# A change to a kernel

A Trainium2 kernel in Tile for eight cores. Each change is traced through the code before it is run; then its result is given, and at the end why.

## The inputs

From the reference program:

~~~python
kernel_name = 'mk_sandwich_d1_jaxref_r4_a9d572'
~~~

The reference program's inputs, by name, type and shape, before any split over the cores:

~~~text
L0_attn_x: bfloat16 [4, 512, 512]
L0_attn_W_xproj: bfloat16 [96, 512]
L0_attn_W_dt: bfloat16 [512, 64]
L0_attn_b_dt: bfloat16 [512]
L0_attn_A_log: bfloat16 [512, 16]
L0_attn_D_param: bfloat16 [512]
L0_ffn_router_w: bfloat16 [32, 512]
L0_ffn_e_bias: bfloat16 [32]
L0_ffn_W_gate: bfloat16 [32, 512, 256]
L0_ffn_W_up: bfloat16 [32, 512, 256]
L0_ffn_W_down: bfloat16 [32, 256, 512]
L0_ffn_shared_gate: bfloat16 [512, 512]
L0_ffn_shared_up: bfloat16 [512, 512]
L0_ffn_shared_down: bfloat16 [512, 512]
~~~

## The kernel

This version passes the check below. Lines that stand in the diff are not repeated here, as marked.

~~~python
import contextlib
import ml_dtypes
import numpy as np
from concourse import bass, mybir
from concourse.replica_groups import (
    PhysicalAddress,
    get_dma_mask_from_physical,
    logical_to_physical_core_id,
)
BF = mybir.dt.bfloat16
F32 = mybir.dt.float32
OP = mybir.AluOpType
AF = mybir.ActivationFunctionType
AX = mybir.AxisListType
ALL = ("core_a", "core_b", "hbm")
GROUPS = [list(range(8))]
CAP = 80
def input_shard_spec():
    return {
        "L0_attn_x": (("core_a", "core_b"), None, None),
        "L0_attn_W_dt": ("hbm", None),
        "L0_attn_b_dt": ("hbm",),
        "L0_attn_A_log": ("hbm", None),
        "L0_ffn_W_gate": (ALL, None, None),
        "L0_ffn_W_up": (ALL, None, None),
        "L0_ffn_W_down": (ALL, None, None),
    }
def rank_phys(arm, r):
    return logical_to_physical_core_id(arm.logical - arm.logical % 8 + r, arm.node_id_4)
def peer(arm, r):
    ph = rank_phys(arm, r)
    pa = PhysicalAddress.from_phys(ph, node_id=arm.node_id_4)
    return dict(
        pid=pa.pnc,
        routing_id=pa.rid,
        dma_engine_mask=get_dma_mask_from_physical(arm.pa.phys, ph),
    )
def engines_of(arm, src, dst):
    return bin(get_dma_mask_from_physical(rank_phys(arm, src), rank_phys(arm, dst))).count("1")
def const_bf():
    c = np.zeros((128, 704), np.float32)
    i = np.arange(128)
    c[:, 0:128] = np.eye(128)
    c[:, 128:256] = i[:, None] < i[None, :]
    c[:, 256:384] = 1.0
    c[:, 384:704] = np.repeat(np.arange(80), 4)[None, :]
# ... lines 47 to 54 stand in the diff
    return c
def kernel(tc, ins, outs):
    nc = tc.nc
    POOL = mybir.EngineType.Pool
    x = ins["L0_attn_x"]
    out = outs[0][:].rearrange("b t d -> (b t) d")
    pid_v = nc.vector.partition_id()
    half_v = pid_v % 2
    tile_v = (pid_v // 2) * 4 + half_v
    with contextlib.ExitStack() as st:
        cp = st.enter_context(tc.sbuf_pool(name="const", bufs=1))
        wk = st.enter_context(tc.sbuf_pool(name="work", bufs=2))
        pp = st.enter_context(tc.psum_pool(name="ps", bufs=1))
        dp = st.enter_context(tc.tile_pool(name="dr", bufs=1, space=bass.MemoryType.DRAM))
        est = contextlib.ExitStack()
        ep = est.enter_context(tc.sbuf_pool(name="early", bufs=1))
        def ps(shape, dt=F32, name="g"):
            return pp.tile(shape, dt, tag="g", bufs=6, name=name)
        def yb(shape, name):
            return pp.tile(shape, F32, tag="y", bufs=2, name=name)
        LNEXP, SILU = "natural_log_exp_and_others", "silu_and_others"
        nc.scalar.preload_act_table_set(LNEXP)
        xs = ep.tile([128, 4, 512], BF, name="xs")
        cbt = nc.inline_tensor(const_bf(), name="cbt")
        cft = nc.inline_tensor(const_f32(), name="cft")
        cb = cp.tile([128, 704], BF, name="cb")
        cf = cp.tile([128, 610], F32, name="cf")
        wxp = ep.tile([96, 512], BF, name="wxp")
        wdt = ep.tile([128, 2, 64], BF, name="wdt")
        wdtT = ep.tile([65, 256], BF, name="wdtT")
        alog = ep.tile([128, 2, 16], BF, name="alog")
        dpar = ep.tile([128, 512], BF, name="dpar")
        rw = ep.tile([32, 512], BF, name="rw")
        ebias = cp.tile([128, 32], BF, name="ebias")
        SY = nc.sync
        SY.dma_start(out=xs[:, 0, :], in_=x[0, 0:128, :])
        SY.dma_start(out=xs[:, 1, :], in_=x[0, 128:256, :])
        SY.dma_start(out=wxp[:], in_=ins["L0_attn_W_xproj"][:, :])
        SY.dma_start(out=cb[:], in_=cbt[:])
        SY.dma_start(out=wdt[:], in_=ins["L0_attn_W_dt"][:].rearrange("(b p) r -> p b r", p=128))
        SY.dma_start(out=wdtT[64:65, :], in_=ins["L0_attn_b_dt"][:].unsqueeze(0))
        SY.dma_start(out=alog[:], in_=ins["L0_attn_A_log"][:].rearrange("(b p) n -> p b n", p=128))
        SY.dma_start(out=xs[:, 2, :], in_=x[0, 256:384, :])
        SY.dma_start(out=xs[:, 3, :], in_=x[0, 384:512, :])
        SY.dma_start(out=cf[:], in_=cft[:])
# ... lines 100 to 106 stand in the diff
        def weight_prep():
            pt = ps([128, 4, 96], BF)
            for k in range(4):
                nc.tensor.transpose(pt[:, k, :], wxp[:, k * 128 : (k + 1) * 128], ident[0:96, 0:96])
            nc.vector.tensor_copy(wxpT[:], pt[:])
            pt = ps([64, 2, 128], BF)
            for b in range(2):
                nc.tensor.transpose(pt[:, b, :], wdt[:, b, :], ident)
            nc.vector.tensor_copy(wdtT[0:64, :], pt[:].rearrange("p b d -> p (b d)"))
            nc.scalar.activation(aneg[:], alog[:], AF.Exp)
            nc.gpsimd.tensor_scalar(aneg[:], aneg[:], -1.0, None, OP.mult)
        wxpT = ep.tile([128, 4, 96], BF, name="wxpT")
        aneg = ep.tile([128, 2, 16], F32, name="aneg")
        mv = cp.tile([128, 4, 2], F32, name="mv")
        rs0 = cp.tile([128, 4], F32, name="rs0")
        ln0 = cp.tile([128, 4], F32, name="ln0")
        nm0 = cp.tile([128, 4], F32, name="nm0")
        xn = ep.tile([128, 4, 512], BF, name="xn")
        BC = [ep.tile([128, 2, 16, 256], BF, name=f"BC{s}") for s in range(2)]
        delta = [ep.tile([128, 2, 256], F32, name=f"delta{s}") for s in range(2)]
# ... lines 127 to 147 stand in the diff
            for k in range(4):
                nc.tensor.matmul(xd[:], wxpT[:, k, :], xnT[:, k, :], start=(k == 0), stop=(k == 3))
            bcT = ep.tile([96, 256], BF, name=f"bcT{s}")
            nc.vector.tensor_copy(bcT[64:96, :], xd[64:96, :])
            draw = ep.tile([65, 256], BF, name=f"draw{s}")
            nc.gpsimd.memset(draw[64:65, :], 1.0)
# ... lines 154 to 184 stand in the diff
        rwT = cp.tile([128, 4, 32], BF, name="rwT")
        pt = ps([128, 4, 32], BF)
# ... lines 187 to 229 stand in the diff
                    cnt[0] += 1
                    for i in range(4):
# ... lines 232 to 242 stand in the diff
                    for i in range(4):
# ... lines 244 to 249 stand in the diff
        RA = [cp.tile([128, 8, 64], BF, name=f"RA{j}") for j in range(2)]
        r1 = yD
        x2h = cp.tile([128, 2, 512], BF, name="x2h")
        x2l = cp.tile([128, 2, 512], BF, name="x2l")
        hT = cp.tile([128, 4, 256], BF, name="hT")
        lT = cp.tile([128, 4, 256], BF, name="lT")
        nm1 = cp.tile([128, 2], F32, name="nm1")
        pay = cp.tile([128, 2, 64], BF, name="pay")
        wgt = cp.tile([128, 2, 32], BF, name="wgt")
        def exchange(j, yps):
            ysb = cp.tile([128, 2, 256], BF, name=f"ysb{j}")
            nc.scalar.copy(ysb[:], yps[:])
            with tc.collective(replica_groups=GROUPS, shared_outs=[yc[j][:]], sems=1, alternate_barrier_sems=True, stream="e1") as cc:
                (sm,) = cc.sems
                for arm in tc.SwitchCoreId([POOL], n=256):
                    me = arm.logical % 8
                    hf = me % 2
                    cc.remote_dma(yc[j][:, hf, :], ysb[:, 1 - hf, :], remote_sem=sm, **peer(arm, me ^ 1))
                    cc.remote_dma(yc[j][:, hf, :], ysb[:, hf, :], remote_sem=sm, **peer(arm, me))
                    cc.wait_inc(sm, engines_of(arm, me, me) + engines_of(arm, me ^ 1, me), acquire=[yc[j][:]])
        def front(j, after_logits=None, after_pos=None):
            def t1x(name, w=1, dt=F32):
                return cp.tile([128, w], dt, name=f"{name}{j}")
            mv1, mv2 = t1x("mv1", 2), t1x("mv2", 2)
            rs1, rs2, nm2, lt = t1x("rs1"), t1x("rs2"), t1x("nm2"), t1x("lt")
            nc.vector.tensor_tensor(yD[:, j, :], yD[:, j, :], yc[j][:].rearrange("p a d -> p (a d)"), OP.add)
            bs = wk.tile([128, 6], F32, name="bs")
            nc.vector.bn_stats(bs[:], yD[:, j, :])
            nc.vector.bn_aggr(mv1[:], bs[:])
            rstd_of(rs1[:], mv1[:, 1:2], lt[:])
            nc.vector.scalar_tensor_tensor(r1[:, j, :], yD[:, j, :], rs1[:], xo[:, j, :], OP.mult, OP.add)
            bs = wk.tile([128, 6], F32, name="bs")
            nc.vector.bn_stats(bs[:], r1[:, j, :])
            nc.vector.bn_aggr(mv2[:], bs[:])
            rstd_of(rs2[:], mv2[:, 1:2], lt[:])
            nc.vector.scalar_tensor_tensor(nm2[:], mv2[:, 0:1], -1.0, rs2[:], OP.mult, OP.mult)
            x2f = wk.tile([128, 512], F32, tag="f512", bufs=1, name="x2f")
            nc.vector.tensor_scalar(x2h[:, j, :], r1[:, j, :], rs2[:], nm2[:], OP.mult, OP.add)
            nc.scalar.activation(x2f[:], r1[:, j, :], AF.Identity, bias=nm2[:], scale=rs2[:])
            nc.vector.tensor_tensor(x2l[:, j, :], x2f[:], x2h[:, j, :], OP.subtract)
            nc.vector.scalar_tensor_tensor(nm1[:, j : j + 1], mv1[:, 0:1], -1.0, rs1[:], OP.mult, OP.mult)
            with tc.collective(replica_groups=GROUPS, shared_outs=[XA[j][:]], sems=1, stream="xa") as cc:
                (sm,) = cc.sems
                inc = cc.remote_dma_broadcast_einops(XA[j][:], x2h[:, j, :], remote_sem=sm, repeat="R p f -> S p R f")
                cc.wait_inc(sm, inc, acquire=[XA[j][:]])
            jt = slice(j * 128, (j + 1) * 128)
            for src, dst in ((x2h, hT), (x2l, lT)):
                pt = ps([128, 4, 128], BF)
                for k in range(4):
                    nc.tensor.transpose(pt[:, k, :], src[:, j, k * 128 : (k + 1) * 128], ident)
                nc.scalar.copy(dst[:, :, jt], pt[:])
            lg = ps([128, 32])
            for k in range(4):
                nc.tensor.matmul(lg[:], hT[:, k, jt], rwT[:, k, :], start=(k == 0), stop=False)
            for k in range(4):
                nc.tensor.matmul(lg[:], lT[:, k, jt], rwT[:, k, :], start=False, stop=(k == 3))
            sco, sc = t1x("sco", 32), t1x("sc", 32)
            sco_i = nc.scalar.activation(sco[:], lg[:], AF.Exp, scale=-1.0)
            if after_logits is not None:
                after_logits(sco_i)
            nc.vector.tensor_scalar(sco[:], sco[:], 1.0, None, OP.add)
            nc.vector.reciprocal(sco[:], sco[:])
            nc.vector.tensor_tensor(sc[:], sco[:], ebias[:], OP.add)
            scg = sc[:].rearrange("p (g e) -> p g e", e=4)
            M = cp.tile([128, 8, 2], F32, name=f"M{j}")
            N = cp.tile([128, 8, 2], F32, name=f"N{j}")
            t1, t2, t3 = t1x("t1", 8), t1x("t2", 8), t1x("t3", 8)
            nc.vector.tensor_tensor(M[:], scg[:, :, 0:2], scg[:, :, 2:4], OP.max)
            nc.vector.tensor_tensor(N[:], scg[:, :, 0:2], scg[:, :, 2:4], OP.min)
            nc.vector.tensor_tensor(t1[:], M[:, :, 0], M[:, :, 1], OP.max)
            nc.vector.tensor_tensor(t2[:], M[:, :, 0], M[:, :, 1], OP.min)
            nc.vector.tensor_tensor(t3[:], N[:, :, 0], N[:, :, 1], OP.max)
            nc.vector.tensor_tensor(t2[:], t2[:], t3[:], OP.max)
            nc.vector.tensor_tensor(t1[:], t1[:], t2[:], OP.add)
            g8, e8, msk = t1x("g8", 8), t1x("e8", 8), t1x("msk", 32)
            mk, wun, wsum, big = t1x("mk", 32, BF), t1x("wun", 32), t1x("wsum"), t1x("big", 32)
            nc.vector.max(g8[:], t1[:])
            nc.vector.scalar_tensor_tensor(msk[:].rearrange("p (g e) -> p g e", e=4), t1[:].unsqueeze(2).to_broadcast([128, 8, 4]), g8[:, 2:3], scg, OP.is_ge, OP.mult)
            nc.vector.tensor_tensor(msk[:], msk[:], cf[:, 2:34], OP.add)
            nc.vector.max(e8[:], msk[:])
            nc.vector.tensor_scalar(mk[:], msk[:], e8[:, 3:4], None, OP.is_ge)
            pos = ps([128, 2, 32])
            nc.tensor.matmul(pos[:, 0, :], tri, mk[:], start=True, stop=True)
            nc.tensor.matmul(pos[:, 1, :], ones, mk[:], start=True, stop=True)
            if after_pos is not None:
                after_pos()
            nc.vector.tensor_scalar(big[:], mk[:], -1000.0, 1000.0, OP.mult, OP.add)
            nc.vector.tensor_tensor(pay[:, j, 0:32], pos[:, 0, :], big[:], OP.add)
            nc.vector.tensor_copy(pay[:, j, 32:64], pos[:, 1, :])
            with tc.collective(replica_groups=GROUPS, shared_outs=[RA[j][:]], sems=1, stream="ra") as cc:
                (sm,) = cc.sems
                inc = cc.remote_dma_broadcast_einops(RA[j][:], pay[:, j, :], remote_sem=sm, repeat="R p f -> S p R f")
                cc.wait_inc(sm, inc, acquire=[RA[j][:]])
            nc.vector.scalar_tensor_tensor(wun[:], msk[:], e8[:, 3:4], sco[:], OP.is_ge, OP.mult, accum_out=wsum[:])
            nc.vector.tensor_scalar(wsum[:], wsum[:], 1e-20, None, OP.add)
            nc.vector.reciprocal(wsum[:], wsum[:])
            nc.vector.tensor_scalar(wgt[:, j, :], wun[:], wsum[:], 2.5, OP.mult, OP.mult)
        wg = cp.tile([128, 4, 4, 256], BF, name="wg")
        wu = cp.tile([128, 4, 4, 256], BF, name="wu")
# ... lines 349 to 364 stand in the diff
        yps0 = scan(0)
# ... lines 366 to 394 stand in the diff
        for j in range(2):
            nc.vector.tensor_copy(totw[:, :, :, j, :], RA[j][:, :, bass.ds(pid_v * 4 + 32, 4)].rearrange("p (b h) e -> p e b h", h=2))
        totwf = totw[:].rearrange("p e b j h -> p (e b j h)")
        nc.vector.tensor_tensor_scan(pin[:].rearrange("p e t -> p (e t)"), cf[:, 34:98], totwf, 0.0, OP.mult, OP.add)
        nc.vector.tensor_tensor(pin[:].rearrange("p e t -> p (e t)"), pin[:].rearrange("p e t -> p (e t)"), totwf, OP.subtract)
        pg = cp.tile([128, 2, 4, 2, 4], BF, name="pg")
        S = lp.tile([128, 2, 8, CAP, 4], BF, name="S")
        pinv = pin[:].rearrange("p e (b j h) -> p j b h e", j=2, h=2)
        for j in range(2):
# ... lines 404 to 466 stand in the diff
                for ib in range(2):
                    for k in range(4):
# ... lines 469 to 498 stand in the diff
            lt3 = cp.tile([128, 1], F32, name=f"lt3{j}")
            fin = cp.tile([128, 512], BF, name=f"fin{j}")
            bs = wk.tile([128, 6], F32, name="bs")
            nc.vector.bn_stats(bs[:], po[j][:])
            nc.vector.bn_aggr(mv3[:], bs[:])
            rstd_of(rs3[:], mv3[:, 1:2], lt3[:])
            nc.vector.scalar_tensor_tensor(nm3[:], mv3[:, 0:1], -1.0, rs3[:], OP.mult, OP.mult)
            nc.vector.tensor_tensor(nm3[:], nm3[:], nm1[:, j : j + 1], OP.add)
            ff = wk.tile([128, 512], F32, tag="f512", bufs=1, name="ff")
            for q in range(2):
                qs = slice(q * 256, (q + 1) * 256)
                nc.scalar.activation(ff[:, qs], po[j][:, qs], AF.Identity, bias=nm3[:], scale=rs3[:])
                nc.vector.tensor_tensor(fin[:, qs], ff[:, qs], r1[:, j, qs], OP.add)
            with tc.collective(replica_groups=GROUPS, shared_outs=[XA[j][:]], sems=2, alternate_barrier_sems=True, stream=f"gt{j}") as cc:
                for arm in tc.SwitchCoreId([POOL], n=256):
                    me = arm.logical % 8
                    if me == 0:
                        cc.wait_entry_barrier(synchronizes=[XA[j][:]])
                        cc.wait_inc(cc.sems[0], sum(engines_of(arm, r, 0) for r in range(1, 4)), acquire=[XA[j][:, 1:4, :]])
                        cc.wait_inc(cc.sems[1], sum(engines_of(arm, r, 0) for r in range(4, 8)), acquire=[XA[j][:, 4:8, :]])
                    else:
                        cc.remote_dma(XA[j][:, me, :], fin[:], remote_sem=cc.sems[me // 4], **peer(arm, 0))
            nc.sync.dma_start(out=ov[:, j, 0, 0], in_=fin[:])
            nc.sync.dma_start(out=ov[:, j, 0, 1], in_=XA[j][:, 1, :])
            nc.scalar.dma_start(out=ov[:, j, 1], in_=XA[j][:, 2:4, :])
            nc.sync.dma_start(out=ov[:, j, 2], in_=XA[j][:, 4:6, :])
            nc.scalar.dma_start(out=ov[:, j, 3], in_=XA[j][:, 6:8, :])
~~~

## The check

Each version is built for the chip and then run in the instruction-level simulator with its race detector on. The run must end, and the outputs must be finite and agree with the reference within bounds. A version can fail by a data race, a semaphore race, a deadlock, NaN or inf, wrong values, a read of memory that it has not written, or a refusal by the build. The simulator fills memory that was never written with NaN and refuses most reads of bytes that still belong to an earlier tile. Tile gives a tile its slot at its first write; tiles of one tag take their slots in the order in which the code first writes them, while other ready work may be reordered; a deadlock over slots is found when the kernel is built.

## Change 1, to the kernel above

~~~diff
--- before.py
+++ after.py
@@ -47,8 +47,9 @@
     return c.astype(ml_dtypes.bfloat16)
 def const_f32():
     c = np.zeros((128, 34 + 64 + 512), np.float32)
-    c[:, 0] = np.arange(128)
-    c[:, 1] = 1e-5
+    p = np.arange(128)
+    c[:, 0] = p % 64
+    c[:, 1] = np.where(p % 32 < 16, 64 + p % 32, -1)
     c[:, 2:34] = -(np.arange(32) + 1) * 1e-30
     c[:, 34:98] = np.arange(64) % 16 != 0
     c[:, 98:610] = np.arange(512) % 16 != 0
@@ -100,7 +101,7 @@
         epst = cp.tile([128, 1], F32, name="epst")
         nc.vector.memset(epst[:], 1e-5)
         ident, tri, ones, iota = cb[:, 0:128], cb[:, 128:256], cb[:, 256:384], cb[:, 384:704]
-        slotp, eps = cf[:, 0:1], epst[:]
+        slotab, slotc, eps = cf[:, 0:1], cf[:, 1:2], epst[:]
         def rstd_of(dst, var, tmp):
             nc.scalar.activation(tmp, var, AF.Ln, bias=eps)
             nc.scalar.activation(dst, tmp, AF.Exp, scale=-0.5)
@@ -127,21 +128,23 @@
         u = [ep.tile([128, 2, 256], BF, name=f"u{s}") for s in range(2)]
         last_bc = [None]
         Bfirst = []
-        def pre(s):
+        def pre(s, weights=None):
             for t in (2 * s, 2 * s + 1):
                 bs = wk.tile([128, 6], F32, name="bs")
                 nc.vector.bn_stats(bs[:], xs[:, t, :])
                 nc.vector.bn_aggr(mv[:, t, :], bs[:])
             tt = slice(2 * s, 2 * s + 2)
             rstd_of(rs0[:, tt], mv[:, tt, 1], ln0[:, tt])
+            if weights is not None:
+                weights()
             nc.vector.scalar_tensor_tensor(nm0[:, tt], mv[:, tt, 0], -1.0, rs0[:, tt], OP.mult, OP.mult)
             for t in (2 * s, 2 * s + 1):
                 nc.vector.tensor_scalar(xn[:, t, :], xs[:, t, :], rs0[:, t : t + 1], nm0[:, t : t + 1], OP.mult, OP.add)
             xnT = ep.tile([128, 4, 256], BF, name=f"xnT{s}")
             for kk in range(2):
                 pt = ps([128, 2, 256], BF)
-                for k in range(2):
-                    for t in range(2):
+                for t in range(2):
+                    for k in range(2):
                         nc.tensor.transpose(pt[:, k, t * 128 : (t + 1) * 128], xn[:, 2 * s + t, (2 * kk + k) * 128 : (2 * kk + k + 1) * 128], ident)
                 (nc.vector.tensor_copy if kk else nc.scalar.copy)(xnT[:, 2 * kk : 2 * kk + 2, :], pt[:])
             xd = ps([96, 256])
@@ -154,31 +157,35 @@
             nc.scalar.copy(draw[0:64, :], xd[0:64, :])
             bcd = dp.tile([32, 256], BF, name=f"bcd{s}")
             nc.sync.dma_start(out=bcd[:], in_=bcT[64:96, :])
-            if s == 0:
-                for hf in range(2):
-                    bp = ps([128, 2, 256])
-                    for i in range(2):
-                        n = 2 * hf + i
-                        nc.tensor.matmul(bp[:, i, :], ident[64:96, 64 + n : 65 + n].to_broadcast([32, 128]), bcT[64:96, :], start=True, stop=True)
-                    Bfirst.append(bp)
-            for g, w in (((1, 0), (0, 1), (2, 0), (1, 1), (3, 0), (2, 1), (3, 1), (0, 0)) if s == 0 else [(g, w) for g in range(4) for w in range(2)]):
-                if True:
-                    last_bc[0] = nc.sync.dma_start(
-                        out=BC[s][:, w, 4 * g : 4 * g + 4, :].rearrange("p n l -> p (n l)"),
-                        in_=bcd[16 * w + 4 * g : 16 * w + 4 * g + 4, :].rearrange("n l -> (n l)").unsqueeze(0).to_broadcast([128, 1024]),
-                    )
+            for g, w in ((1, 0), (0, 1), (2, 0), (1, 1), (3, 0), (2, 1), (3, 1), (0, 0)) if s == 0 else [(g, w) for g in range(4) for w in range(2)]:
+                last_bc[0] = nc.sync.dma_start(
+                    out=BC[s][:, w, 4 * g : 4 * g + 4, :].rearrange("p n l -> p (n l)"),
+                    in_=bcd[16 * w + 4 * g : 16 * w + 4 * g + 4, :].rearrange("n l -> (n l)").unsqueeze(0).to_broadcast([128, 1024]),
+                )
             z = ps([128, 2, 256])
+            na = ep.tile([128, 2, 256], F32, name="na")
             for b in range(2):
                 nc.tensor.matmul(z[:, b, :], wdtT[:, b * 128 : (b + 1) * 128], draw[:], start=True, stop=True)
-            na = ep.tile([128, 2, 256], F32, name="na")
-            nc.scalar.activation(na[:], z[:], AF.Abs)
-            nc.scalar.activation(na[:], na[:], AF.Exp, scale=-1.0)
-            nc.scalar.activation(na[:], na[:], AF.Ln, bias=1.0)
-            nc.vector.scalar_tensor_tensor(delta[s][:], z[:], 0.0, na[:], OP.max, OP.add)
-            nc.vector.tensor_tensor(u[s][:], delta[s][:], xnT[:, bass.ds(half_v * 2, 2), :], OP.mult)
-        weight_prep()
-        pre(0)
-        pre(1)
+                if s == 0 and b == 0:
+                    for hf in range(2):
+                        bp = ps([128, 2, 256])
+                        for i in range(2):
+                            n = 2 * hf + i
+                            nc.tensor.matmul(bp[:, i, :], ident[64:96, 64 + n : 65 + n].to_broadcast([32, 128]), bcT[64:96, :], start=True, stop=True)
+                        Bfirst.append(bp)
+            def softplus(b):
+                nc.scalar.activation(na[:, b, :], z[:, b, :], AF.Abs)
+                nc.scalar.activation(na[:, b, :], na[:, b, :], AF.Exp, scale=-1.0)
+                nc.scalar.activation(na[:, b, :], na[:, b, :], AF.Ln, bias=1.0)
+                nc.vector.scalar_tensor_tensor(delta[s][:, b, :], z[:, b, :], 0.0, na[:, b, :], OP.max, OP.add)
+                nc.vector.tensor_tensor(u[s][:, b : b + 1, :], delta[s][:, b : b + 1, :], xnT[:, bass.ds(half_v * 2 + b, 1), :], OP.mult)
+            softplus(0)
+            return softplus
+        with tc.manual_schedule(engines={mybir.EngineType.PE, mybir.EngineType.Activation, mybir.EngineType.DVE}):
+            sp0 = pre(0, weight_prep)
+            dbx0 = ep.tile([128, 4, 256], BF, name="dbx", bufs=3)
+            for hf in range(2):
+                nc.vector.tensor_tensor(dbx0[:, 2 * hf : 2 * hf + 2, :], u[0][:, 0:1, :].to_broadcast([128, 2, 256]), Bfirst[hf][:], OP.mult)
         SY.dma_start(out=dpar[:], in_=ins["L0_attn_D_param"][:].unsqueeze(0).to_broadcast([128, 512]))
         SY.dma_start(out=rw[:], in_=ins["L0_ffn_router_w"][:, :])
         SY.dma_start(out=ebias[:], in_=ins["L0_ffn_e_bias"][:].unsqueeze(0).to_broadcast([128, 32]))
@@ -187,43 +194,38 @@
         for k in range(4):
             nc.tensor.transpose(pt[:, k, :], rw[:, k * 128 : (k + 1) * 128], ident[0:32, 0:32])
         nc.scalar.copy(rwT[:], pt[:])
+        def own_tokens():
+            for j in range(2):
+                own = bass.ds(half_v + 2 * j, 1)
+                nc.vector.tensor_copy(rso[:, j : j + 1], rs0[:, own])
+                nc.vector.tensor_copy(nmo[:, j : j + 1], nm0[:, own])
+                nc.vector.tensor_copy(xo[:, j, :].unsqueeze(1), xs[:, own, :])
+                nc.scalar.activation(yD[:, j, :], xo[:, j, :], AF.Identity, bias=nmo[:, j : j + 1], scale=rso[:, j : j + 1])
+                nc.gpsimd.tensor_tensor(yD[:, j, :], yD[:, j, :], dpar[:], OP.mult)
         xo = cp.tile([128, 2, 512], F32, name="xo")
         yD = cp.tile([128, 2, 512], F32, name="yD")
         rso = cp.tile([128, 2], F32, name="rso")
         nmo = cp.tile([128, 2], F32, name="nmo")
-        for j in range(2):
-            own = bass.ds(half_v + 2 * j, 1)
-            nc.vector.tensor_copy(rso[:, j : j + 1], rs0[:, own])
-            nc.vector.tensor_copy(nmo[:, j : j + 1], nm0[:, own])
-            nc.vector.tensor_copy(xo[:, j, :].unsqueeze(1), xs[:, own, :])
-            nc.scalar.activation(yD[:, j, :], xo[:, j, :], AF.Identity, bias=nmo[:, j : j + 1], scale=rso[:, j : j + 1])
-            nc.gpsimd.tensor_tensor(yD[:, j, :], yD[:, j, :], dpar[:], OP.mult)
         zero = cp.tile([128, 512], BF, name="zero")
         nc.gpsimd.memset(zero[:], 0.0)
-        carry = ep.tile([128, 2, 16, 1], BF, name="carry")
         NDA = 3
         dAt = [ep.tile([128, 4, 256], F32, name=f"dAt{i}") for i in range(NDA)]
         for t_ in dAt:
             nc.gpsimd.memset(t_[:, :, 0:1], 0.0)
         dA0 = ep.tile([128, 2, 16], F32, name="dA0")
         cnt = [0]
-        ON_POOL = {(0, 0, 3), (0, 1, 1), (0, 1, 3), (1, 0, 1), (1, 0, 3), (1, 1, 1)}
+        ON_POOL = {(0, 0, 3), (0, 1, 2), (1, 0, 1), (1, 0, 3), (1, 1, 1), (1, 1, 3)}
+        dcar = ep.tile([128, 2, 16, 1], F32, name="dcar")
         def scan(s):
             yps = yb([128, 2, 256], f"yps{s}")
             nc.tensor.matmul(yps[:].rearrange("p a d -> p (a d)"), zero[:, 0:128], zero[:], start=True, stop=False, skip_group_check=True)
-            if s == 1:
-                for b in range(2):
-                    nc.gpsimd.tensor_scalar(dA0[:, b, :], aneg[:, b, :], delta[1][:, b, 0:1], None, OP.mult)
-                nc.scalar.activation(dA0[:], dA0[:], AF.Exp)
-                nc.gpsimd.tensor_tensor(dA0[:], dA0[:], carry[:].rearrange("p b n o -> p b (n o)"), OP.mult)
             for b in range(2):
                 for g in range(4):
                     gs = slice(4 * g, 4 * g + 4)
-                    dbx = ep.tile([128, 4, 256], BF, name="dbx", bufs=3)
                     if (s, b, g) == (0, 0, 0):
-                        for hf in range(2):
-                            nc.vector.tensor_tensor(dbx[:, 2 * hf : 2 * hf + 2, :], u[s][:, b : b + 1, :].to_broadcast([128, 2, 256]), Bfirst[hf][:], OP.mult)
+                        dbx = dbx0
                     else:
+                        dbx = ep.tile([128, 4, 256], BF, name="dbx", bufs=3)
                         eng = nc.gpsimd if (s, b, g) in ON_POOL else nc.vector
                         eng.tensor_tensor(dbx[:], u[s][:, b : b + 1, :].to_broadcast([128, 4, 256]), BC[s][:, 0, gs, :], OP.mult)
                     dA = dAt[cnt[0] % NDA]
@@ -232,11 +234,13 @@
                         n = 4 * g + i
                         nc.scalar.activation(dA[:, i, 1:256], delta[s][:, b, 1:256], AF.Exp, scale=aneg[:, b, n : n + 1])
                     if s == 1:
-                        nc.gpsimd.tensor_tensor(dbx[:, :, 0:1], dbx[:, :, 0:1], dA0[:, b, gs].unsqueeze(2), OP.add)
+                        nc.vector.tensor_tensor(dbx[:, :, 0:1], dbx[:, :, 0:1], dcar[:, b, gs, :], OP.add)
                     h = ep.tile([128, 4, 256], BF, name="hh", bufs=4)
-                    nc.vector.tensor_tensor_scan(h[:].rearrange("p n l -> p (n l)"), dA[:].rearrange("p n l -> p (n l)"), dbx[:].rearrange("p n l -> p (n l)"), 0.0, OP.mult, OP.add)
+                    step = 4 if s == 0 else 2
+                    for i in range(0, 4, step):
+                        nc.vector.tensor_tensor_scan(*[v[:, i : i + step, :].rearrange("p n l -> p (n l)") for v in (h, dA, dbx)], 0.0, OP.mult, OP.add)
                     if s == 0:
-                        nc.gpsimd.tensor_copy(carry[:, b, gs, :], h[:, :, 255:256])
+                        nc.vector.tensor_tensor(dcar[:, b, gs, :], h[:, :, 255:256], dA0[:, b, gs].unsqueeze(2), OP.mult)
                     hc = ep.tile([128, 4, 256], BF, name="hc", bufs=3)
                     eng = nc.vector if (s, b, g) == (1, 1, 3) else nc.gpsimd
                     eng.tensor_tensor(hc[:], h[:], BC[s][:, 1, gs, :], OP.mult)
@@ -244,6 +248,10 @@
                         last = b == 1 and g == 3 and i == 3
                         for t in range(2):
                             nc.tensor.matmul(yps[:, t, b * 128 : (b + 1) * 128], hc[:, i, t * 128 : (t + 1) * 128], ident, start=False, stop=last, skip_group_check=True)
+                    if (s, b, g) == (0, 0, 0):
+                        second_half()
+                    if s * 8 + b * 4 + g >= 3:
+                        ffn_piece()
             return yps
         yc = [cp.tile([128, 2, 256], BF, name=f"yc{j}") for j in range(2)]
         XA = [cp.tile([128, 8, 512], BF, name=f"XA{j}") for j in range(2)]
@@ -349,16 +357,28 @@
         wd = cp.tile([128, 4, 2, 512], BF, name="wd")
         shT = [cp.tile([128, 4, 512], BF, name="sh" + nm) for nm in ("gate", "up", "down")]
         sgT, suT, sdT = shT
-        def load_ffn():
+        pieces = []
+        for w, nm in enumerate(("gate", "up", "down")):
+            raw = wk.tile([128, 4, 512], BF, name="shraw", bufs=3)
+            pieces += [(w, raw, k) for k in range(4)]
+        def ffn_piece():
+            if pieces:
+                w, raw, k = pieces.pop(0)
+                pt = ps([128, 512], BF)
+                for b in range(4):
+                    nc.tensor.transpose(pt[:, b * 128 : (b + 1) * 128], raw[:, b, k * 128 : (k + 1) * 128], ident)
+                nc.scalar.copy(shT[w][:, k, :], pt[:])
+        def second_half():
+            sp0(1)
+            sp1 = pre(1)
+            sp1(1)
+            for b in range(2):
+                nc.gpsimd.tensor_scalar(dA0[:, b, :], aneg[:, b, :], delta[1][:, b, 0:1], None, OP.mult)
+            nc.scalar.activation(dA0[:], dA0[:], AF.Exp)
+            own_tokens()
             with tc.issue_after(last_bc[0].ins):
-                for tr, nm in zip(shT, ("gate", "up", "down")):
-                    raw = wk.tile([128, 4, 512], BF, name="shraw", bufs=3)
-                    nc.sync.dma_start(out=raw[:], in_=ins["L0_ffn_shared_" + nm][:].rearrange("(b p) d -> p b d", p=128))
-                    for k in range(4):
-                        pt = ps([128, 512], BF)
-                        for b in range(4):
-                            nc.tensor.transpose(pt[:, b * 128 : (b + 1) * 128], raw[:, b, k * 128 : (k + 1) * 128], ident)
-                        nc.scalar.copy(tr[:, k, :], pt[:])
+                for w, nm in enumerate(("gate", "up", "down")):
+                    nc.sync.dma_start(out=pieces[4 * w][1][:], in_=ins["L0_ffn_shared_" + nm][:].rearrange("(b p) d -> p b d", p=128))
                 nc.sync.dma_start(out=wg[:], in_=ins["L0_ffn_W_gate"][:].rearrange("e (k p) i -> p e k i", p=128))
                 nc.sync.dma_start(out=wu[:], in_=ins["L0_ffn_W_up"][:].rearrange("e (k p) i -> p e k i", p=128))
                 nc.sync.dma_start(out=wd[:], in_=ins["L0_ffn_W_down"][:].rearrange("e (k p) d -> p e k d", p=128))
@@ -366,29 +386,29 @@
         exchange(0, yps0)
         front(0)
         yps1 = scan(1)
-        load_ffn()
         exchange(1, yps1)
         est.close()
         lp = st.enter_context(tc.sbuf_pool(name="late", bufs=1))
         HsT = lp.tile([128, 4, 256], BF, name="HsT")
-        def shared(ib):
+        hold = []
+        def shared_mm(ib):
             gu = ps([128, 2, 256])
             for w, sT in enumerate((sgT, suT)):
                 for k in range(4):
                     nc.tensor.matmul(gu[:, w, :], sT[:, k, ib * 128 : (ib + 1) * 128], hT[:, k, :], start=(k == 0), stop=(k == 3))
             sg = wk.tile([128, 256], F32, name="sg")
             nc.scalar.activation(sg[:], gu[:, 0, :], AF.Silu)
+            return ib, sg, gu
+        def shared_mul(ib, sg, gu):
             nc.vector.tensor_tensor(HsT[:, ib, :], sg[:], gu[:, 1, :], OP.mult)
         def after_logits(ins_):
             with tc.issue_after(ins_.ins):
                 nc.scalar.preload_act_table_set(SILU)
-            shared(0)
-            shared(1)
+            hold.append(shared_mm(0))
         def after_pos():
-            shared(2)
-            shared(3)
+            hold.append(shared_mm(1))
         PE = mybir.EngineType.PE
-        late = st.enter_context(tc.manual_schedule(engines={PE}))
+        late = st.enter_context(tc.manual_schedule(engines={PE, mybir.EngineType.DVE}))
         front(1, after_logits, after_pos)
         totw = cp.tile([128, 4, 4, 2, 2], F32, name="totw")
         pin = cp.tile([128, 4, 16], F32, name="pin")
@@ -404,63 +424,68 @@
             nc.vector.tensor_tensor(pg[:, j], RA[j][:, :, bass.ds(pid_v * 4, 4)].rearrange("p (b h) e -> p b h e", h=2), pinv[:, j], OP.add)
         for j in range(2):
             for q in range(4):
-                s_ins = nc.vector.tensor_tensor(
+                nc.vector.tensor_tensor(
                     S[:, j, 2 * q : 2 * q + 2],
                     pg[:, j, q].unsqueeze(2).to_broadcast([128, 2, CAP, 4]),
                     iota.rearrange("p (s e) -> p s e", e=4).unsqueeze(1).to_broadcast([128, 2, CAP, 4]),
                     OP.is_equal,
                 )
-                if j == 0 and q == 3:
-                    mid_s = s_ins
+                if j == 0:
+                    shared_mul(*hold[q]) if q < 2 else None
+        def to_slots(src, name):
+            pt = ps([32, 2, 128], BF)
+            for j in range(2):
+                nc.tensor.transpose(pt[:, j, :], src[j], ident)
+            sT = lp.tile([32, 256], BF, name=name + "T")
+            nc.scalar.copy(sT[:], pt[:].rearrange("p j t -> p (j t)"))
+            sd = dp.tile([4, 8, 256], BF, name=name + "d")
+            nc.sync.dma_start(out=sd[:].rearrange("e r t -> r e t"), in_=sT[:])
+            dst = lp.tile([128, 3, 8, 256], BF, name=name)
+            for ch, rows in ((0, 64), (1, 64), (2, 32)):
+                for q in range(128 // rows):
+                    e = q + 2 * ch if ch < 2 else q
+                    nc.sync.dma_start(
+                        out=dst[q * rows : (q + 1) * rows, ch].rearrange("p r t -> p (r t)"),
+                        in_=sd[e : e + 1].rearrange("e r t -> e (r t)").to_broadcast([rows, 2048]),
+                    )
+            return dst
+        WB = to_slots([wgt[:, j, :] for j in range(2)], "WB")
         tota = lp.tile([128, 32, 4, 2, 2], F32, name="tota")
         pall = lp.tile([128, 32, 16], F32, name="pall")
         for j in range(2):
             nc.scalar.copy(tota[:, :, :, j, :], RA[j][:, :, 32:64].rearrange("p (b h) e -> p e b h", h=2))
         totaf = tota[:].rearrange("p e b j h -> p (e b j h)")
-        ST = []
-        pwd = dp.tile([64, 256], BF, name="pwd")
-        pwT = lp.tile([64, 256], BF, name="pwT")
-        with tc.issue_after(mid_s.ins):
-            nc.vector.tensor_tensor_scan(pall[:].rearrange("p e t -> p (e t)"), cf[:, 98:610], totaf, 0.0, OP.mult, OP.add)
-            pws = []
-            for j in range(2):
-                off = cp.tile([128, 32], F32, name=f"off{j}")
-                tv = bass.ds(tile_v + 2 * j, 1)
-                nc.vector.tensor_tensor(off[:].unsqueeze(2), pall[:, :, tv], tota[:].rearrange("p e b j h -> p e (b j h)")[:, :, tv], OP.subtract)
-                pw = cp.tile([128, 64], BF, name=f"pw{j}")
-                nc.vector.tensor_tensor(pw[:, 0:32], pay[:, j, 0:32], off[:], OP.add)
-                nc.gpsimd.tensor_copy(pw[:, 32:64], wgt[:, j, :])
-                pws.append(pw)
+        nc.vector.tensor_tensor_scan(pall[:].rearrange("p e t -> p (e t)"), cf[:, 98:610], totaf, 0.0, OP.mult, OP.add)
+        pws = []
+        for j in range(2):
+            off = cp.tile([128, 32], F32, name=f"off{j}")
+            tv = bass.ds(tile_v + 2 * j, 1)
+            nc.vector.tensor_tensor(off[:].unsqueeze(2), pall[:, :, tv], tota[:].rearrange("p e b j h -> p e (b j h)")[:, :, tv], OP.subtract)
+            pw = cp.tile([128, 32], BF, name=f"pw{j}")
+            nc.vector.tensor_tensor(pw[:], pay[:, j, 0:32], off[:], OP.add)
+            pws.append(pw[:])
         XT = lp.tile([128, 4, 4, CAP], BF, name="XT")
         xps = [ps([128, CAP, 4]) for _ in range(4)]
         def disp(t):
             j, r = t // 8, t % 8
             for k in range(4):
                 nc.tensor.matmul(xps[k][:], XA[j][:, r, k * 128 : (k + 1) * 128], S[:, j, r], start=(t == 0), stop=(t == 15))
-        for t in range(10):
+        for t in range(9):
             disp(t)
-        pt = ps([64, 2, 128], BF)
-        for j in range(2):
-            nc.tensor.transpose(pt[:, j, :], pws[j][:], ident)
-        for t in range(10, 16):
+        ST = to_slots(pws, "ST")
+        for t in range(9, 16):
             disp(t)
-        nc.scalar.copy(pwT[:], pt[:].rearrange("p j t -> p (j t)"))
-        nc.sync.dma_start(out=pwd[:], in_=pwT[:])
-        for j in range(2):
-            S_ = lp.tile([CAP, 32, 128], BF, name=f"ST{j}")
-            W_ = lp.tile([CAP, 32, 128], BF, name=f"WB{j}")
-            nc.sync.dma_start(out=S_[:], in_=pwd[0:32, j * 128 : (j + 1) * 128].unsqueeze(0).to_broadcast([CAP, 32, 128]))
-            nc.sync.dma_start(out=W_[:], in_=pwd[32:64, j * 128 : (j + 1) * 128].unsqueeze(0).to_broadcast([CAP, 32, 128]))
-            ST.append((S_, W_))
         for k in range(4):
             (nc.vector.tensor_copy if k % 2 else nc.scalar.copy)(XT[:, k, :, :], xps[k][:].rearrange("p s e -> p e s"))
+        for ib in (2, 3):
+            hold.append(shared_mm(ib))
+        for e_ in hold[2:]:
+            shared_mul(*e_)
         po = [yb([128, 512], f"po{j}") for j in range(2)]
-        for j in range(2):
-            for ib in range(4):
-                nc.tensor.matmul(po[j][:], HsT[:, ib, j * 128 : (j + 1) * 128], sdT[:, ib, :], start=(ib == 0), stop=False)
-        Yall = lp.tile([CAP, 8, 4, 512], BF, name="Yall")
-        Ye = [lp.tile([CAP, 512], BF, name=f"Ye{e}") for e in range(4)]
-        Hes = []
+        Yall = lp.tile([128, 8, 3, 512], BF, name="Yall")
+        Ye = lp.tile([128, 3, 512], BF, name="Ye")
+        He = lp.tile([128, 4, 2, 96], BF, name="He")
+        nc.gpsimd.memset(He[:, :, :, CAP:96], 0.0)
         for e in range(4):
             gu = ps([128, 4, CAP])
             for w, ww in enumerate((wg, wu)):
@@ -469,30 +494,32 @@
                         nc.tensor.matmul(gu[:, 2 * w + ib, :], ww[:, e, k, ib * 128 : (ib + 1) * 128], XT[:, k, e, :], start=(k == 0), stop=(k == 3))
             sg = wk.tile([128, 2, CAP], F32, name="sge")
             silu_i = nc.scalar.activation(sg[:], gu[:, 0:2, :], AF.Silu)
-            He = wk.tile([128, 2, CAP], BF, name="He", bufs=4)
-            nc.vector.tensor_tensor(He[:], sg[:], gu[:, 2:4, :], OP.mult)
-            Hes.append(He)
+            nc.vector.tensor_tensor(He[:, e, :, 0:CAP], sg[:], gu[:, 2:4, :], OP.mult)
         with tc.issue_after(silu_i.ins):
             nc.scalar.preload_act_table_set(LNEXP)
-        with tc.collective(replica_groups=GROUPS, shared_outs=[Yall[:]], sems=4, stream="ya") as cc:
-            for e in range(4):
-                yp = ps([CAP, 512])
-                for ib in range(2):
-                    nc.tensor.matmul(yp[:], Hes[e][:, ib, :], wd[:, e, ib, :], start=(ib == 0), stop=(ib == 1))
-                nc.scalar.copy(Ye[e][:, 0:256], yp[:, 0:256])
-                nc.vector.tensor_copy(Ye[e][:, 256:512], yp[:, 256:512])
-                inc = cc.remote_dma_broadcast_einops(Yall[:, :, e, :], Ye[e][:], remote_sem=cc.sems[e], repeat="R p f -> S p R f")
-                cc.wait_inc(cc.sems[e], inc, acquire=[Yall[:, :, e, :]])
-        for j in range(2):
-            S_, W_ = ST[j]
-            nc.vector.tensor_scalar(S_[:], S_[:], slotp[0:CAP, :], None, OP.is_equal)
-            for q in range(2):
-                nc.vector.tensor_tensor(S_[:, 16 * q : 16 * q + 16], S_[:, 16 * q : 16 * q + 16], W_[:, 16 * q : 16 * q + 16], OP.mult)
+        with tc.collective(replica_groups=GROUPS, shared_outs=[Yall[:]], sems=3, stream="ya") as cc:
+            for ch in range(3):
+                yp = ps([128, 512])
+                rows = 32 if ch == 2 else 64
+                for q in range(128 // rows):
+                    e = q if ch == 2 else 2 * ch + q
+                    for ib in range(2):
+                        nc.tensor.matmul(yp[q * rows : (q + 1) * rows, :], He[:, e, ib, 64:96] if ch == 2 else He[:, e, ib, 0:64], wd[:, e, ib, :], start=(ib == 0), stop=(ib == 1))
+                nc.scalar.copy(Ye[:, ch, 0:256], yp[:, 0:256])
+                nc.vector.tensor_copy(Ye[:, ch, 256:512], yp[:, 256:512])
+                inc = cc.remote_dma_broadcast_einops(Yall[:, :, ch, :], Ye[:, ch, :], remote_sem=cc.sems[ch], repeat="R p f -> S p R f")
+                cc.wait_inc(cc.sems[ch], inc, acquire=[Yall[:, :, ch, :]])
+        for j in range(2):
+            for ib in range(4):
+                nc.tensor.matmul(po[j][:], HsT[:, ib, j * 128 : (j + 1) * 128], sdT[:, ib, :], start=(ib == 0), stop=False)
+        for ch in range(3):
+            nc.vector.tensor_scalar(ST[:, ch], ST[:, ch], slotc if ch == 2 else slotab, None, OP.is_equal)
+            nc.vector.tensor_tensor(ST[:, ch], ST[:, ch], WB[:, ch], OP.mult)
         ov = out.rearrange("(b j h p) d -> p j b h d", p=128, j=2, h=2)
         for j in range(2):
-            for e in range(4):
+            for ch in range(3):
                 for r in range(8):
-                    nc.tensor.matmul(po[j][:], ST[j][0][:, r * 4 + e, :], Yall[:, r, e, :], start=False, stop=(e == 3 and r == 7))
+                    nc.tensor.matmul(po[j][:], ST[:, ch, r, j * 128 : (j + 1) * 128], Yall[:, r, ch, :], start=False, stop=(ch == 2 and r == 7))
             mv3 = cp.tile([128, 2], F32, name=f"mv3{j}")
             rs3 = cp.tile([128, 1], F32, name=f"rs3{j}")
             nm3 = cp.tile([128, 1], F32, name=f"nm3{j}")
~~~

### Trace

1. The diff, in order.
   - `const_f32`: `cf[:,0]` becomes p%64, and `cf[:,1]` becomes 64+p%32 or -1.
   - Names: `slotp` becomes `slotab` and `slotc`.
   - `pre`: takes a `weights` callback, swaps its transpose loops, moves `Bfirst` between the two `z` matmuls, and returns `softplus(b)`. `dbx0` is built early under manual order.
   - `own_tokens` is now a function.
   - `scan`: `carry` is dropped, `dcar` [128,2,16,1] F32 is added, and the `dA0` computation leaves the head of `scan(1)`. The scan runs in two steps for s=1, and `second_half` and `ffn_piece` are called inside the loop.
   - FFN loads: split into `pieces`, 12 transposes.
   - Shared expert: split into `shared_mm` and `shared_mul`. DVE also goes under manual order.
   - `to_slots`: makes `WB` and `ST` as [128,3,8,256].
   - Expert output: packed in three chunks, with 3 semaphores on stream "ya".

2. `const_f32` and `slotc`. For ch 0 and 1, partition p holds expert 2*ch+p//64, slot p%64. For ch 2, p holds expert p//32, slot 64+p%32 when p%32<16, else -1. At p=0 this gives 64, at p=15 79, at p=16 -1, and at p=96 64. CAP is 80, so slots 64..79 fit exactly. `eps` comes from `epst`, set by `memset(epst[:], 1e-5)`, so losing 1e-5 in column 1 harms nothing.

3. `pre(0, weight_prep)`. Are `wxpT`, `wdtT` and `aneg` written before use? `weights()` runs after `rstd_of` and before the `xd` matmuls, which read `wxpT`, and before the `z` matmuls, which read `wdtT`. `aneg` is read first in `scan`. All are written earlier in the code, so this closes.

4. PSUM order in `pre(0)`. Tag g has 6 slots of one bank: two in `weight_prep`, two for `xnT`, then `xd`, `z`, `bp`, `bp`. The first four are released by copies, as is `xd`. `z` stays live until `sp0(1)`; both `bp` tiles end with the `dbx0` products. Three are live at the peak after that stretch, so 6 slots suffice. `z[:,0]` and `z[:,1]` share a bank, each a one-matmul group; the Trainium skill's PSUM page says `first_mm` clears bits and not data, so the second start leaves the first half's values intact.

5. `na` has one buffer. For s=0 it is written by `softplus(0)` and by `sp0(1)`; the second tile's first write comes in `pre(1)`, which `second_half` calls after `sp0(1)`. The order holds.

6. `scan`, first trip (s,b,g)=(0,0,0). `dbx = dbx0`, written by two products of `u[0][:,0]` and `Bfirst`. `dA = dAt[0]`; column 0 is zeroed by the Pool memset and columns 1..255 come from Exp. `step` is 4, so there is one `tensor_tensor_scan` over 1024 elements into `h`. All operands are written.

7. Same trip, next line: `nc.vector.tensor_tensor(dcar[:, b, gs, :], h[:, :, 255:256], dA0[:, b, gs].unsqueeze(2), OP.mult)`. Who writes `dA0[:,0,0:4]` before it? `dA0 = ep.tile([128, 2, 16], F32, name="dA0")` only declares it. The old writers at the head of `scan(1)` are deleted. The new ones are `nc.gpsimd.tensor_scalar(dA0[:, b, :], aneg[:, b, :], delta[1][:, b, 0:1], ...)` and the Exp after it, both in `second_half`.

8. When does `second_half` run? The only call is `if (s, b, g) == (0, 0, 0): second_half()`, after the `hc` product and the eight `yps` matmuls of that same trip. So in the code `dcar` for (0,0,0) reads `dA0` before any instruction has written it. `delta[1]`, its input, also comes only from `pre(1)` inside `second_half`. Could scheduling repair this? Dependencies follow trace order: the later write of `dA0` counts as a write after that read and is held behind it. Reordering therefore cannot bring the write first.

9. Later trips. At (0,0,1) `dA0[:,0,4:8]` is written, since `second_half` has run; (0,1,3) reads `dA0[:,1,12:16]`, also written. Only group 0 of b=0 is exposed. Its `dcar[:,0,0:4]` is consumed at (1,0,0) by `dbx[:, :, 0:1] += dcar`, which seeds the s=1 recurrence, so the bad value would flow into `h`, `yps1` and the output if the read were let through.

10. The rest of the second half. `pieces` holds 12 entries. `ffn_piece` is called from index 3 to 15, so 5 times in `scan(0)` and 8 in `scan(1)`: 13 calls, and the last finds an empty list. The raw tiles are filled by DMAs traced in `second_half` at index 0, before index 3. No unwritten read there.

11. `own_tokens` runs after `pre(1)`, so `rs0`, `nm0` and `xs` are complete for columns 2 and 3; `dpar` was loaded earlier. `exchange` and `front(0)` follow `scan(0)`, so `yD` and `xo` exist in time.

12. Shared expert. `hold[0]` comes at `after_logits`, `hold[1]` at `after_pos`, and the `q < 2` calls at j=0 consume both. Entries 2 and 3 are consumed after `XT`. `HsT` is then complete for ib 0..3 before the `po` matmuls, which are now issued after the "ya" block. This closes.

13. `to_slots`. `sT` row r*4+e goes to `sd[e,r,:]`: 8x4 rows, matching 32. Chunk 0 fills partitions 0..63 from e=0 and 64..127 from e=1; chunk 2 fills four blocks of 32. `WB` and `ST` are fully written, 128 partitions for each `ch`.

14. Expert output. `He[:, :, :, 80:96]` is zeroed on Pool and 0:80 is written per e, so `He[:, e, ib, 64:96]` is all written. `yp` regions start at partitions 0 and 64, or at 0, 32, 64 and 96, separate quadrants; the zero regions do not cross groups. Each of the three semaphores has one broadcast and one wait.

15. Weighing. The chunked expert path, the slot constants and the PSUM tags close. The read in step 7 is certain on every schedule, in the first loop trip, long before any collective. `dA0` at that read has no writer in the code before it and, since Tile gives slots at the first write, not even a slot. The forecast is a read of memory never written. NaN on the way to the output would be a consequence, met only if that read were allowed.

Verdict before the run: it reads memory that it has not written, or goes out of bounds (chance of passing: 4 in 100).

### Result

The version read memory that it had not written, or went out of bounds.

~~~text
concourse.bass_interp.WorkerFailure: Worker process crashed during simulation: 1 (exit code 1), 2 (exit code 1), 3 (exit code 1), 4 (exit code 1), 5 (exit code 1), 6 (exit code 1), 7 (exit code 1), 8 (exit code 1)
Worker 1 raised RuntimeError: Attempt to read data for sbuf tensor dA0_245 (id: 46) accessed memory that's uninitialized
(The other workers' errors are in this exception's `raised`, and on stderr.)
~~~

## Trying a fix

Steps 7 and 8 found it: the uninitialized sbuf tensor dA0_245 (id: 46) is `dA0`, read by the `dcar` product before `second_half` writes it. Worker 1 names the read. Tracing that product after the call supplies the writer; moving the call would reorder more work.

~~~diff
--- before.py
+++ after.py
@@ -240,6 +240,4 @@
                     for i in range(0, 4, step):
                         nc.vector.tensor_tensor_scan(*[v[:, i : i + step, :].rearrange("p n l -> p (n l)") for v in (h, dA, dbx)], 0.0, OP.mult, OP.add)
-                    if s == 0:
-                        nc.vector.tensor_tensor(dcar[:, b, gs, :], h[:, :, 255:256], dA0[:, b, gs].unsqueeze(2), OP.mult)
                     hc = ep.tile([128, 4, 256], BF, name="hc", bufs=3)
                     eng = nc.vector if (s, b, g) == (1, 1, 3) else nc.gpsimd
@@ -251,4 +249,6 @@
                     if (s, b, g) == (0, 0, 0):
                         second_half()
+                    if s == 0:
+                        nc.vector.tensor_tensor(dcar[:, b, gs, :], h[:, :, 255:256], dA0[:, b, gs].unsqueeze(2), OP.mult)
                     if s * 8 + b * 4 + g >= 3:
                         ffn_piece()
~~~

All eight `dcar` products now follow the writes of `dA0`, and the first use of `dcar` still comes later, in `scan(1)`. The first `h` stays live across `second_half`, which writes no tile of tag `hh`, and the tag has 4 buffers, so no cycle over slots arises. No space is added. The remaining risk is a race or wrong value in the reworked second half or the chunked expert path, which the stopped run never reached. Chance of passing: 88 in 100.

The patched version passed the check.

The run confirms that the fault is gone in the simulator and that nothing hidden behind it failed; the patched version was not run on a chip. The patch cures the fault: `dcar` is now formed from a written `dA0`. Each part of the change stays; given up is the early release of the first `h`, held through `second_half`. By the code, moving the `second_half()` call ahead of the product would also put the writers of `dA0` first. "Worker 1 names the read" overstates: it names the tensor, no instruction.

## Why change 1 failed

The deciding rule is Tile's dependency tracking: a write traced later waits for an earlier read of the same bytes, so no schedule can supply the value. Before the change, `scan(0)` only stored `carry`, and the head of `scan(1)` computed the decay and multiplied it by `carry` in that order, after `pre(1)`.

A chip would be harmed too (not run): the read would fetch whatever bytes lie there, and `dcar[:, 0, 0:4]` feeds the `dbx` column 0 of the second half's recurrence, hence the output.

The trace in hindsight. The forecast was right, by the right cause. Steps 7 and 8 decided it, and both hold.

Step 1 is false at "12 transposes": `pieces` has 12 entries, and `ffn_piece` issues four transposes for each, 48 in all. Step 3 is false in saying that `aneg` is read first in `scan`: the multiply by -1.0 in `weight_prep` reads it before that, after the Exp that writes it. Step 15's "not even a slot" is not borne out: the build went through, and the message reports a read of the memory of `dA0_245`, so the tensor had a place. None of the three changes the forecast.

The result agrees with step 8 that reordering does not bring the write first. The patched version bears out, on the simulator, the closings of steps 10 to 14, which the failing run did not report on.

To carry over. When a change moves a buffer's writers into a function called inside a loop, compare the place of that call with the first read of the buffer in the same trip, not only with reads in later trips.
